# Start-up token sums of the first super-block: sharing of work and semaphore counts between the Pool and Vector engines

A Trainium2 kernel in raw Bass, reviewed for correctness before it was run.

## The reference

~~~python
import numpy as np
import jax
import jax.numpy as jnp
def _softmax(x, axis=-1):
    return jax.nn.softmax(x, axis=axis)
def _gelu(x):
    return jax.nn.gelu(x, approximate=True)
def _silu(x):
    return jax.nn.silu(x)
def _sigmoid(x):
    return jax.nn.sigmoid(x)
def _layernorm(x, axis=-1, eps=1e-05):
    m = jnp.mean(x, axis=axis, keepdims=True)
    v = jnp.var(x, axis=axis, keepdims=True)
    return (x - m) / jnp.sqrt(v + eps)
def _scatter_add(tgt, idx, src, axis=0):
    return tgt.at[idx].add(src)
def _segment_sum(src, seg, n):
    return jax.ops.segment_sum(src, seg, n)
kernel_name = 'mk_cond_resid_d2_seqx_r2_223f79'
def setup_inputs(seed: int=0):
    np.random.seed(seed)
    _w = jnp.asarray
    def _rec_inputs():
        import jax
        import jax.numpy as jnp
        _rk = jax.random.key(seed)
        x = -0.0003929 + 0.9999 * jax.random.normal(jax.random.fold_in(_rk, 1), (2, 2048, 512), jnp.float32)
        _lenS = 2048 - jax.random.randint(jax.random.fold_in(_rk, 7), (2,), 0, max(1, 2048 // 4) + 1, jnp.int32)
        _lenS2 = 2048 - jax.random.randint(jax.random.fold_in(_rk, 8), (2,), 0, max(1, 2048 // 4) + 1, jnp.int32)
        itok_B_0_2 = jax.random.randint(jax.random.fold_in(_rk, 11), (2,), 0, 3, jnp.int32)
        itok_B_0_63 = jax.random.randint(jax.random.fold_in(_rk, 12), (2,), 0, 64, jnp.int32)
        return (x, itok_B_0_2, itok_B_0_63)
    x, itok_B_0_2, itok_B_0_63 = _rec_inputs()
    def _L0_cond_setup():
        import jax, jax.numpy as jnp
        import numpy as np
        B, S, D, F, E = (8, 1024, 512, 2048, 5)
        def _dense(x, wi_, wo_):
            return jax.nn.relu(x @ wi_) @ wo_
        key = jax.random.key(seed)
        ks = jax.random.split(key, 9)
        sc = 0.02
        return {'hidden_states': jax.random.normal(ks[0], (B, S, D), jnp.float32), 'type_label': jax.random.randint(ks[1], (B,), 0, E, jnp.int32), 'wi': jax.random.normal(ks[2], (E, D, F), jnp.float32) * sc, 'wo': jax.random.normal(ks[3], (E, F, D), jnp.float32) * sc, 'swi': jax.random.normal(ks[4], (2, D, F), jnp.float32) * sc, 'swo': jax.random.normal(ks[5], (2, F, D), jnp.float32) * sc, 'g1': jax.random.normal(ks[6], (3 * D, D), jnp.float32) * sc, 'g2': jax.random.normal(ks[7], (D, 3), jnp.float32) * sc}
    _L0_cond_all = _L0_cond_setup()
    _L0_cond_in = {k: v for k, v in _L0_cond_all.items() if k in ('wi', 'wo', 'swi', 'swo', 'g1', 'g2')}
    del _L0_cond_all
    def _L1_cond_setup():
        import jax, jax.numpy as jnp
        import numpy as np
        NUM_CATEGORIES = 64
        INPUT_DIM = 512
        HIDDEN_DIM = 512
        B = 128
        S = 64
        key = jax.random.key(seed)
        kx, kc, kw = jax.random.split(key, 3)
        x = jax.random.normal(kx, (B, S, INPUT_DIM), dtype=jnp.float32)
        cat_ids = jax.random.randint(kc, (B,), 0, NUM_CATEGORIES, dtype=jnp.int32)
        W = 0.02 * jax.random.normal(kw, (NUM_CATEGORIES, INPUT_DIM, HIDDEN_DIM), dtype=jnp.float32)
        b = jnp.zeros((NUM_CATEGORIES, HIDDEN_DIM), dtype=jnp.float32)
        return {'x': x, 'cat_ids': cat_ids, 'W': W, 'b': b}
    _L1_cond_all = _L1_cond_setup()
    _L1_cond_in = {k: v for k, v in _L1_cond_all.items() if k in ('W', 'b')}
    del _L1_cond_all
    return {'x': x, 'itok_B_0_2': itok_B_0_2, 'itok_B_0_63': itok_B_0_63, 'L0_cond_wi': _L0_cond_in['wi'], 'L0_cond_wo': _L0_cond_in['wo'], 'L0_cond_swi': _L0_cond_in['swi'], 'L0_cond_swo': _L0_cond_in['swo'], 'L0_cond_g1': _L0_cond_in['g1'], 'L0_cond_g2': _L0_cond_in['g2'], 'L1_cond_W': _L1_cond_in['W'], 'L1_cond_b': _L1_cond_in['b']}
def reference(x, itok_B_0_2, itok_B_0_63, L0_cond_wi, L0_cond_wo, L0_cond_swi, L0_cond_swo, L0_cond_g1, L0_cond_g2, L1_cond_W, L1_cond_b):
    import jax
    import jax.numpy as jnp
    def _L0_cond_ref(hidden_states, type_label, wi, wo, swi, swo, g1, g2):
        import jax, jax.numpy as jnp
        import numpy as np
        B, S, D, F, E = (8, 1024, 512, 2048, 5)
        def _dense(x, wi_, wo_):
            return jax.nn.relu(x @ wi_) @ wo_
        x = hidden_states
        s0 = _dense(x, swi[0], swo[0])
        s1 = _dense(x, swi[1], swo[1])
        wi_sel = wi[type_label]
        wo_sel = wo[type_label]
        h = jax.nn.relu(jnp.einsum('bsd,bdf->bsf', x, wi_sel))
        eo = jnp.einsum('bsf,bfd->bsd', h, wo_sel)
        gate_in = jnp.concatenate([eo[:, 0], s0[:, 0], s1[:, 0]], axis=-1)
        w = jax.nn.softmax(jax.nn.relu(gate_in @ g1) @ g2, axis=-1)
        w = w[:, :, None, None]
        return eo * w[:, 0] + s0 * w[:, 1] + s1 * w[:, 2]
    def _L1_cond_ref(x, cat_ids, W, b):
        import jax, jax.numpy as jnp
        import numpy as np
        NUM_CATEGORIES = 64
        INPUT_DIM = 512
        HIDDEN_DIM = 512
        B = 128
        S = 64
        selected_W = W[cat_ids]
        selected_b = b[cat_ids]
        out = jnp.einsum('bsd,bdh->bsh', x, selected_W) + selected_b[:, None, :]
        return out
    x = x + _L0_cond_ref(x, itok_B_0_2, L0_cond_wi, L0_cond_wo, L0_cond_swi, L0_cond_swo, L0_cond_g1, L0_cond_g2)
    x = x + _L1_cond_ref(x, itok_B_0_63, L1_cond_W, L1_cond_b)
    return x
_drawn_inputs = setup_inputs
def setup_inputs(seed=0):
    import zlib
    import numpy as np
    out = dict(_drawn_inputs(seed))
    spreads = {'L1_cond_b': (0.0, 0.1)}
    factors = {'L0_cond_g1': 8.0, 'L0_cond_g2': 8.0}
    for name, (base, spread) in spreads.items():
        noise = np.random.default_rng([zlib.crc32(name.encode()), seed]).standard_normal(out[name].shape)
        drawn = base * np.exp(spread * noise) if base else spread * noise
        out[name] = jnp.asarray(drawn.astype(out[name].dtype))
    for name, factor in factors.items():
        out[name] = (out[name] * factor).astype(out[name].dtype)
    return out
~~~

## The kernel before

This version failed with a semaphore race:

~~~text
SemaphoreRace: Pool (I-3249) increments semaphore 108:token_sums_T3_T2_T1 from 2 to 3 and is not ordered after DVE (I-8452)'s wait for it >= 1, which can be met by DVE (I-8449) (incremented it to 1) and also by this update: on hardware the wait may pass after either.
~~~

Parts that the change does not touch are left out, as marked.

~~~python
from contextlib import ExitStack
import concourse.bass as bass
from concourse import mybir
F32 = mybir.dt.float32
F32R = mybir.dt.float32r
I32 = mybir.dt.int32
ALU = mybir.AluOpType
ACT = mybir.ActivationFunctionType
AX_X = mybir.AxisListType.X
P = 128
D = 512
KD = D // P
TB = 512
NBATCH, SEQ = 2, 2048
SUPERS = NBATCH * SEQ // (2 * TB)
NETS = 3
GF = 256
HB = 256
STEPS_NET = 4
STEPS_SUPER = NETS * STEPS_NET
STEPS = SUPERS * STEPS_SUPER
HALVES = 2 * STEPS
GATE_PART = [1, 2, 0]
PRODUCTS = 7
UP_BANK = [0, 2, 1, 0, 1, 2, 1]
UP_ANEW = [True, True, False, False, False, False, False]
EARLY = 3
DN_PAIR = [0, 0, 1, 0, 1, 0, 1]
DN_ANEW = [True, False, False, True, False, False, False]
SUM_OF = [None, 0, 1, 3, 3, 1, 2]
SUMS = 4
SUM_LAST = [1, 5, 6, 4]
BEGINS = {1: 1, 2: 2, 3: 3, 6: 4}
ADDS = PRODUCTS - 1
UP_RAW = {0: 0, 3: 1, 5: 3}
DN_RAW = {0: 0, 1: 1, 5: 3}
DN_SUM = {4: 0, 2: 1, 3: 2, 6: 3}
WD_SLOTS = 4
HI_ORDER = [0, 1, 3, 2, 6, 4, 5]
LO_ORDER = [0, 1, 2, 6, 3, 4, 5]
T_COUNT = [(1, 2, 3, 4), (1, 2, 4, 3)]
# ... lines 42 to 53 left out
SETS = (NETS + 1) * STEPS_NET
FIRST_OF_SET = {weight_set(N): N for N in range(STEPS) if prepared(N)}
PREP = [sum(prepared(i) for i in range(N)) for N in range(STEPS + 1)]
PREP_HALF = [sum(prepared_half(i) for i in range(n)) for n in range(HALVES + 1)]
def down_of(N, i):
    return PRODUCTS * N + i
LAST = [0, 1, 3, 2, 5, 4, 6]
LAST_ANEW = [True, False, True, False, False, False, True]
# ... lines 62 to 67 left out
KEPT = [[sum(prepared(e // PRODUCTS) and e % WD_SLOTS == r for e in range(f)) for f in range(PRODUCTS * STEPS + 1)]
        for r in range(WD_SLOTS)]
LOADED = [[sum(not prepared(e // PRODUCTS) and e % WD_SLOTS == r for e in range(f))
# ... lines 71 to 79 left out
BEGUN = [sum(begins(i) for i in range(N)) for N in range(STEPS + 1)]
SPILLS = [sum(spilled(i) for i in range(N)) for N in range(STEPS + 1)]
# ... lines 82 to 86 left out
X_ORDER = [0, 1, 2, 3, 4, 5, 6]
X_ORDER_FIRST = [0, 6, 3, 1, 2, 4, 5]
def x_index(s, i):
    return (X_ORDER if s > 0 else X_ORDER_FIRST).index(i)
PLAIN = [(0, 0, 0, 0), (2, 1, 0, 3), (0, 0, 4, 1), (2, 1, 4, 2), (1, 3, 6, 1), (3, 5, 6, 2), (1, 3, 3, 0), (3, 5, 3, 3)]
PLAIN_WEIGHTS = [(0, 0), (2, 1), (1, 3), (3, 5)]
B12_USED = 3
XADD_BEFORE = {(STEPS - 2, 1): 1, (STEPS - 3, 5): 2, (STEPS - 3, 6): 3, (STEPS - 2, 3): 4}
MIX_SUPERS = SUPERS - 1
SLICES = 4
# ... lines 97 to 106 left out
def build(nc, xT, expert_id, category_id, wi, wo, swi, swo, g1, g2, W, bias, out):
# ... lines 108 to 111 left out
    wu_kept = nc.dram_tensor("wu_kept", [2 * SETS, P, PRODUCTS, 2, HB], F32, kind="Internal").ap()
    wd_kept = nc.dram_tensor("wd_kept", [SETS, PRODUCTS, P, 2, 2, HB], F32, kind="Internal").ap()
    sums_kept = nc.dram_tensor("sums_kept", [SUPERS, NETS, P, SUMS, 2, TB], F32, kind="Internal").ap()
    ctx = ExitStack()
    with ctx:
        def sem(name):
            return ctx.enter_context(nc.semaphore(name))
# ... lines 119 to 128 left out
        KB = 1024
        XH = sb("XH", [P, PRODUCTS, 2 * TB], F32R)
        xl_at = place[0]
        XL = sb("XL", [P, PRODUCTS, 2 * TB], F32R)
        XT = sb("XT", [P, PRODUCTS, 2 * TB], F32, at=xl_at)
        hh_at = place[0]
        HH = sb("HH", [P, PRODUCTS, 2, TB], F32R)
        TOUT = sb("TOUT", [P, 2 * SLICES, D], F32, at=hh_at)
        hl_at = place[0]
        HL = sb("HL", [P, PRODUCTS, 2, TB], F32R)
        HT = sb("HT", [P, PRODUCTS, 2, TB], F32, at=hl_at)
        WS = sb("WS", [P, 4, 2, HB], F32R, at=hh_at + 5 * 4 * KB)
        SR = sb("SR", [P, 4, HB], F32, at=hl_at + 5 * 4 * KB)
        WU = sb("WU", [P, PRODUCTS, 2, HB], F32R)
        WD = sb("WD", [P, WD_SLOTS, 2, 2, HB], F32R)
# ... lines 144 to 146 left out
        ACC = sb("ACC", [P, SUMS, 2, TB])
        r_at = place[0]
        PUR = sb("PUR", [P, 2, 4, HB], F32, at=r_at)
        PUS = sb("PUS", [P, 4, HB], F32, at=r_at + 8 * KB)
        PDR = sb("PDR", [P, 4, 2, HB], F32, at=r_at + 12 * KB)
        PDS = sb("PDS", [P, 4, 2, HB], F32, at=r_at + 20 * KB)
# ... lines 153 to 155 left out
        MB = sb("MB", [P, 2, SUMS, 2 * P], F32, at=r_at + 16 * KB)
        G1c = sb("G1c", [P, KD, D], F32, at=r_at + 16 * KB)
        MX = sb("MX", [P, 2, KD, P], F32, at=r_at + 28 * KB)
        MXL = sb("MXL", [P, 2, KD, P], F32R, at=r_at + 28 * KB)
        MXH = sb("MXH", [P, 2, KD, P], F32R, at=r_at + 32 * KB)
        OUT = sb("OUT", [P, 2, D], F32, at=r_at + 36 * KB)
        XF = sb("XF", [P, SUMS, 2 * TB], F32, at=r_at + 16 * KB)
        XS = sb("XS", [P, 3, 2 * TB], F32, at=r_at + 28 * KB)
# ... lines 164 to 180 left out
        ups_all = ctx.enter_context(nc.psum_tensor("ups", [P, 3, TB], F32))
        ups = [ups_all[:, j, :] for j in range(3)]
        aps = ctx.enter_context(nc.psum_tensor("aps", [P, TB], F32))
        rps = [ctx.enter_context(nc.psum_tensor(f"rps{j}", [P, 2, TB], F32)) for j in range(2)]
# ... lines 185 to 188 left out
        s_xs = [sem(f"tokens_loaded_{j}") for j in range(4)]
        s_xT = sem("token_sums_T3_T2_T1")
        s_x4 = sem("token_sum_T4")
        s_xhi = sem("token_high_parts")
# ... lines 193 to 265 left out
        def _(sp):
# ... lines 267 to 271 left out
            def blocks_up(n, experts):
                N = n // 2
# ... lines 274 to 304 left out
                                 WS[:, 2 * q:2 * q + 2, :, :].bitcast(F32)).then_inc(s_wsk, 16)
            def keep_down(N, i):
                r = down_of(N, i) % WD_SLOTS
                sp.wait_ge(s_wld, PRODUCTS * PREP[N] + i + 1)
                sp.dma_start(wd_kept[weight_set(N), i, :, :, :, :],
                             WD[:, r, :, :, :].bitcast(F32)).then_inc(s_wdk[r], 16)
            def load_up(n, i):
                late = int(i >= EARLY)
                sp.wait_ge(s_up, PRODUCTS * (n - 1) + i + 1)
                sp.wait_ge(s_wuk[late], 16 * PREP_HALF[n])
                if weight_set(n // 2) == 0 and n % 2 == 0:
                    sp.wait_ge(s_wsk, 32)
                sp.dma_start(WU[:, i, :, :].bitcast(F32),
                             wu_kept[2 * weight_set(n // 2) + n % 2, :, i, :, :]).then_inc(s_wu[i], 16)
            def load_down(N, i):
                e = down_of(N, i)
                r = e % WD_SLOTS
                sp.wait_ge(s_dn, e - WD_SLOTS + 1)
                if KEPT[r][e]:
                    sp.wait_ge(s_wdk[r], 16 * KEPT[r][e])
                made = down_of(FIRST_OF_SET[weight_set(N)], product_at(N, i))
                sp.wait_ge(s_wdk[made % WD_SLOTS], 16 * (KEPT[made % WD_SLOTS][made] + 1))
                sp.dma_start(WD[:, r, :, :, :].bitcast(F32),
                             wd_kept[weight_set(N), product_at(N, i), :, :, :, :]).then_inc(s_wd[r], 16)
            def spill(N, j):
                sp.wait_ge(s_acc, add_count(N, SUM_LAST[j]))
                net = net_of(N) if super_of(N) % 2 == 0 else 0
                sp.dma_start(sums_kept[super_of(N), net, :, j, :, :], ACC[:, j, :, :]).then_inc(s_spill[j], 16)
            def load_tokens(s, j):
                k, h = ((0, 0), (1, 0), (1, 1), (0, 1))[j]
                if j < 3:
                    if s > 0:
                        sp.wait_ge(s_xlo, PRODUCTS * s)
                        sp.wait_ge(s_gpart, KD * (3 * (s // 2) + (2 if s % 2 else 0)))
                        if s > 1:
                            sp.wait_ge(s_out, 16 * SLICES * (s - 1))
                    dst = XS[:, j, :]
                elif s > 0:
                    sp.wait_ge(s_up, PRODUCTS * (2 * STEPS_SUPER * s - 1) + 4)
                    dst = XT[:, 3, :]
                else:
                    dst = first_B21
                sp.dma_start(dst, xT[s, :, k, h, :]).then_inc(s_xs[j], 16)
            def load_g1(b, j):
                if j == 0:
                    sp.wait_ge(s_xlo, PRODUCTS * (2 * b + 1))
                    if b > 0:
                        sp.wait_ge(s_out, 16 * SLICES * 2 * b)
                elif j == 1:
                    sp.wait_ge(s_gpart, KD * (3 * b + 1))
                else:
                    sp.wait_ge(s_wld, PRODUCTS * PREP[STEPS_SUPER * (2 * b + 1)])
                sp.dma_start((G1c if j == 2 else G1)[:, :, :], g1_v[GATE_PART[j], :, :, :]).then_inc(s_g1, 16)
            def mix_sums(s, c, net):
                k = mix_loads(s, c) + net
                if c == 0 and net == 0:
                    for j in range(SUMS):
                        sp.wait_ge(s_spill[j], 16 * SPILLS[STEPS_SUPER * (s + 1)])
                    sp.wait_ge(s_wld, PRODUCTS * PREP[STEPS_SUPER * (s + 1)])
                    sp.wait_ge(s_gpart, KD * 3 * (s // 2 + 1))
                if k >= 2:
                    sp.wait_ge(s_ms, k - 1)
                src = sums_kept[s, net, :, :, :, c * P:(c + 1) * P].rearrange("p i b t -> p (i b) t")
                sp.dma_start(MB[:, k % 2, :, :].rearrange("p i (b t) -> p (i b) t", b=2),
                             src).then_inc(s_mb[k % 2], 16)
            def mix_tokens(s, c):
                if c == 0:
                    sp.wait_ge(s_xlo, PRODUCTS * (s + 2))
                else:
                    sp.wait_ge(s_ops, 2 * (SLICES * s + c))
                for k in range(2):
                    sp.dma_start(MX[:, k, :, :],
                                 xT[s, :, k, :, :].rearrange("p h (b t) -> p (h b) t", b=2)[:, :, c * P:(c + 1) * P]
                                 ).then_inc(s_mx, 16)
            def load_category(b, cats):
                sp.wait_ge(s_wlu, 4 * PREP_HALF[2 * STEPS_SUPER * (2 * b + 1)])
                sp.wait_ge(s_wld, PRODUCTS * PREP[STEPS_SUPER * (2 * b + 1)])
                sp.dma_start(Wc[:, :, :], W_v[cats[b], :, :, :]).then_inc(s_wc, 16)
                if b > 0:
                    sp.wait_ge(s_oev, 2 * SLICES * 2 * b)
                sp.dma_start(bias_bc[:, :], bias[bass.ds(cats[b], 1), :].to_broadcast([P, D])).then_inc(s_bias, 16)
            def store(s, c):
                sp.wait_ge(s_oev, 2 * (SLICES * s + c + 1))
                sp.dma_start(out_blk[s, c, :, :, :], OUT[:, :, :]).then_inc(s_out, 16)
            load_tokens(0, 0)
            blocks_up(0, None)
            load_tokens(0, 1)
            load_tokens(0, 2)
            sp.dma_start(ids[:, 0:2], expert_id.rearrange("(a n) -> a n", a=1)).then_inc(s_ids, 16)
            sp.dma_start(ids[:, 2:4], category_id.rearrange("(a n) -> a n", a=1)).then_inc(s_ids, 16)
            load_tokens(0, 3)
            blocks_up(1, None)
            blocks_down(0, None)
            sp.dma_start(g2s[:, :, :], g2_v).then_inc(s_g2, 16)
            keep_first(0)
            keep_first(1)
            sp.wait_ge(s_ids, 32)
            experts = [sp.value_load(ids[0:1, b:b + 1], min_val=0, max_val=wi.shape[0] - 1) for b in range(NBATCH)]
            cats = [sp.value_load(ids[0:1, 2 + b:3 + b], min_val=0, max_val=W.shape[0] - 1) for b in range(NBATCH)]
            blocks_up(2, experts)
            keep_up(1, 0)
            keep_up(1, 1)
            blocks_up(3, experts)
            keep_up(2, 0)
            keep_first_sums()
            keep_down(0, 0)
            keep_down(0, 1)
            for m in range(STEPS):
                N, d = m + 1, m
                a, b = 2 * N, 2 * N + 1
                rel = m % STEPS_SUPER
                s = super_of(m)
                for i in range(PRODUCTS):
                    if i == 5 and m >= 0 and rel == STEPS_SUPER - 2 and s < SUPERS - 1:
                        load_tokens(s + 1, 3)
                    if i == 0 and prepared_half(a):
                        keep_up(a, 1)
                    if i == 0 and prepared_half(a + 2):
                        blocks_up(a + 2, experts)
                    if i == 2 and prepared_half(b):
                        keep_up(b, 0)
                    if i == 4 and prepared_half(b):
                        keep_up(b, 1)
                    if i == 4 and prepared_half(b + 2):
                        blocks_up(b + 2, experts)
                    if i == 5 and prepared_half(b + 1):
                        keep_up(b + 1, 0)
                    for j in (2 * i, 2 * i + 1):
                        n = a + j // PRODUCTS
                        if n + 1 < HALVES and not prepared_half(n + 1):
                            load_up(n + 1, j % PRODUCTS)
                    e = down_of(*place_of(m, i)) + WD_SLOTS
                    if e >= 0 and e // PRODUCTS < STEPS and not prepared(e // PRODUCTS):
                        load_down(e // PRODUCTS, e % PRODUCTS)
                    past, which = place_of(m, i - 1)
                    if past >= 0 and spilled(past):
                        for j in range(SUMS):
                            if SUM_LAST[j] == which:
                                spill(past, j)
                    for k in made_after(past, which):
                        keep_down(k // PRODUCTS, k % PRODUCTS)
                    if i == 3 and prepared(N) and N > 0:
                        blocks_down(N, experts)
                    if True:
                        for ms, c, stage in mix_stages(m, int(i >= 4)):
                            if i == 2 * (ms % 2) and stage == 0 and c == 0:
                                mix_tokens(ms, c)
                                for net in range(min(2, mix_nets(ms))):
                                    mix_sums(ms, c, net)
                            if ms % 2 == 0:
                                if stage == 0 and i == (5 if c % 2 else 3):
                                    mix_sums(ms, c, 2)
                                if stage == 1 and c + 1 < SLICES:
                                    if i in (0, 4):
                                        mix_sums(ms, c + 1, 0)
                                    if i in (2, 6):
                                        mix_sums(ms, c + 1, 1)
                            elif stage == 0 and i in (2, 6) and c + 1 < SLICES:
                                mix_sums(ms, c + 1, 0)
                            if stage == 2 and i in (3, 6):
                                store(ms, c)
                                if c + 1 < SLICES:
                                    mix_tokens(ms, c + 1)
                        if s % 2 == 0 and i == 2 and rel == 7:
                            load_g1(s // 2, 0)
                        if s % 2 == 0 and i == 6 and rel == 8:
                            load_g1(s // 2, 1)
                        if s % 2 == 0 and i == 5 and rel == STEPS_SUPER - 1:
                            load_g1(s // 2, 2)
                        if rel == 10 and i == 2 and s < SUPERS - 1:
                            for j in range(3):
                                load_tokens(s + 1, j)
                        if s % 2 == 1 and rel == 0 and i == 2:
                            load_category(s // 2, cats)
                        if m == STEPS - 4 and i == 1:
                            sp.wait_ge(s_ops, 2 * SLICES * MIX_SUPERS)
                            for k in range(2):
                                sp.dma_start(XF[:, 2 * k:2 * k + 2, :], xT[SUPERS - 1, :, k, :, :]).then_inc(s_xtail, 16)
            for q in range(2 * SLICES):
                sp.wait_ge(s_oev, 2 * SLICES * MIX_SUPERS + q + 1)
                sp.dma_start(out_blk[SUPERS - 1, q % SLICES, :, q // SLICES, :],
                             TOUT[:, q, :]).then_inc(s_out, 16)
            sp.wait_ge(s_out, 16 * (SLICES * MIX_SUPERS + 2 * SLICES))
        def token_sum(eng, s, which):
            last = PRODUCTS * (2 * STEPS_SUPER * s - 1)
            if s > 0:
                eng.wait_ge(s_up, last + (1, 2, 4, 5)[which] + 1)
            if which == 0:
                eng.wait_ge(s_xs[1], 16 * (s + 1))
                eng.wait_ge(s_xs[2], 16 * (s + 1))
                dst, p, q, op = XT[:, 1, :], XS[:, 2, :], XS[:, 1, :], ALU.subtract
            elif which == 1:
                eng.wait_ge(s_xs[0], 16 * (s + 1))
                eng.wait_ge(s_xT, 3 * s + 1)
                dst, p, q, op = XT[:, 2, :] if s > 0 else first_T2, XT[:, 1, :], XS[:, 0, :], ALU.add
            elif which == 2:
                for j in (0, 1):
                    eng.wait_ge(s_xs[j], 16 * (s + 1))
                if s == 0:
                    eng.wait_ge(s_up, B12_USED)
                dst, p, q, op = XT[:, 4, :], XS[:, 1, :], XS[:, 0, :], ALU.subtract
            else:
                eng.wait_ge(s_xs[3], 16 * (s + 1))
                eng.wait_ge(s_xT, 3 * s + 2)
                dst, p, q, op = XT[:, 5, :], XT[:, 3, :], XT[:, 2, :], ALU.subtract
                if s == 0:
                    p, q = first_B21, first_T2
            eng.tensor_tensor(dst, p, q, op).then_inc(s_x4 if which == 3 else s_xT, 1)
        def hidden_sum(eng, N, half, which):
            before = PRODUCTS * (N - 1)
            h11, h12, h22 = (hid[:, q, half, :] for q in range(3))
            if N > 0:
                eng.wait_ge(s_dn, before + (3, 2, 4, 5)[which] + 1)
            elif which == 3:
                eng.wait_ge(s_wsl, 2)
            if which == 0:
                eng.wait_ge(s_relu, 4 * (2 * N + half) + 4)
                dst, p, q, op = HT[:, 3, half, :], h22, h12, ALU.subtract
            elif which == 1:
                eng.wait_ge(s_T[half], 4 * N + T_COUNT[half][0])
                dst, p, q, op = HT[:, 2, half, :], HT[:, 3, half, :], h11, ALU.add
            elif which == 2:
                dst, p, q, op = HT[:, 4, half, :], h12, h11, ALU.subtract
            else:
                eng.wait_ge(s_T[half], 4 * N + T_COUNT[half][1])
                dst, p, q, op = HT[:, 5, half, :], HT[:, 1, half, :], HT[:, 2, half, :], ALU.subtract
            eng.tensor_tensor(dst, p, q, op).then_inc(s_T[half], 1)
        x_from = [(XS, 0, (0, 0), (0, 0)), (XT, 1, (1, 0), (2, 0)), (XT, 2, (2, 0), (0, 1)), (XT, 3, (0, 0), (0, 1)),
                  (XT, 4, (3, 0), (0, 0)), (XT, 5, (0, 1), (0, 0)), (XS, 2, (0, 0), (0, 0))]
        def x_source(s, i):
            if s == 0 and i in (2, 3):
                return first_T2 if i == 2 else first_B21
            return x_from[i][0][:, x_from[i][1], :]
        x_loaded = {0: 0, 3: 3, 6: 2}
        TAIL = [(0, None), (1, None), (3, None), (2, 0), (2, 1)]
        tail_banks = [aps[:, :], ups[2], ups[0], ups[1], rps[1][:, 0, :], rps[1][:, 1, :], rps[0][:, 0, :], rps[0][:, 1, :]]
        def tail_part(t, j, h):
            toks = slice(0, TB) if h is None else slice(2 * P * h, 2 * P * (h + 1))
            return t[:, j, :].rearrange("p (b t) -> p b t", b=2)[:, :, toks]
        @block.gpsimd
        def _(pool):
            def up_sums(n):
                k = 4 * (PREP_HALF[n] - 1)
                A11, A12, A21, A22 = (PUR[:, n % 2, q, :] for q in range(4))
                pool.wait_ge(s_pu[n % 2], 16 * (PREP_HALF[n] // 2 + 1))
                if PREP_HALF[n] > 0:
                    pool.wait_ge(s_wlu, 4 * PREP_HALF[n])
                pool.tensor_tensor(PUS[:, 2, :], A21, A22, ALU.add).then_inc(s_Su, 1)
                pool.tensor_tensor(PUS[:, 0, :], A11, A21, ALU.subtract).then_inc(s_Su, 1)
                pool.wait_ge(s_Su, k + 1)
                pool.tensor_tensor(PUS[:, 1, :], PUS[:, 2, :], A11, ALU.subtract).then_inc(s_Su, 1)
                pool.wait_ge(s_Su, k + 3)
                pool.tensor_tensor(PUS[:, 3, :], A12, PUS[:, 1, :], ALU.subtract).then_inc(s_Su, 1)
            def first_up_sums():
                A11, A12, A21, A22 = (PUR[:, 0, q, :] for q in range(4))
                pool.wait_ge(s_pu[0], 16)
                pool.tensor_tensor(SR[:, 2, :], A21, A22, ALU.add).then_inc(s_S0, 1)
                pool.tensor_tensor(SR[:, 0, :], A11, A21, ALU.subtract).then_inc(s_S0, 1)
                pool.wait_ge(s_S0, 1)
                pool.tensor_tensor(SR[:, 1, :], SR[:, 2, :], A11, ALU.subtract).then_inc(s_S0, 1)
                pool.wait_ge(s_S0, 3)
                pool.tensor_tensor(SR[:, 3, :], A12, SR[:, 1, :], ALU.subtract).then_inc(s_S0, 1)
            def down_sums(N, late):
                k = 4 * PREP[N]
                A11, A12, A21, A22 = (PDR[:, q, :, :] for q in range(4))
                if late:
                    pool.tensor_tensor(PDS[:, 2, :, :], A11, A21, ALU.subtract).then_inc(s_Sd, 1)
                    pool.wait_ge(s_Sd, k + 2)
                    pool.tensor_tensor(PDS[:, 3, :, :], A12, PDS[:, 1, :, :], ALU.subtract).then_inc(s_Sd, 1)
                    return
                pool.wait_ge(s_pd, 16 * (PREP[N] + 1))
                if PREP[N] > 0:
                    pool.wait_ge(s_wld, PRODUCTS * PREP[N])
                pool.tensor_tensor(PDS[:, 0, :, :], A21, A22, ALU.add).then_inc(s_Sd, 1)
                pool.wait_ge(s_Sd, k + 1)
                pool.tensor_tensor(PDS[:, 1, :, :], PDS[:, 0, :, :], A11, ALU.subtract).then_inc(s_Sd, 1)
            def category_identity(b):
                pool.wait_ge(s_wc, 16 * (b + 1))
                for k in range(KD):
                    diag = Wc[:, k, k * P:(k + 1) * P]
                    pool.tensor_tensor(diag, diag, ident[:, :], ALU.add).then_inc(s_wci, 1)
            pool.memset(ones[:, :], 1.0).then_inc(s_ones, 1)
            pool.memset(ident[:, :], 0.0).then_inc(s_idz, 1)
            pool.wait_ge(s_idz, 1)
            pool.affine_select(out=ident[:, :], in_=ident[:, :], compare_op=ALU.not_equal, fill=1.0,
                               base=0, pattern=[[-1, P]], channel_multiplier=1).then_inc(s_ident, 1)
            pool.wait_ge(s_ident, 1)
            up_sums(1)
            first_up_sums()
            token_sum(pool, 0, 2)
            token_sum(pool, 0, 3)
            up_sums(2)
            hidden_sum(pool, 0, 0, 0)
            hidden_sum(pool, 0, 0, 1)
            down_sums(0, False)
            down_sums(0, True)
            hidden_sum(pool, 0, 0, 2)
            for m in range(STEPS):
                N, d = m + 1, m
                hidden_sum(pool, d, 0, 3)
                if prepared_half(2 * N + 1):
                    up_sums(2 * N + 1)
                if prepared_half(2 * N + 2):
                    up_sums(2 * N + 2)
                if N < STEPS:
                    hidden_sum(pool, N, 0, 0)
                    hidden_sum(pool, N, 0, 1)
                if prepared(N):
                    down_sums(N, False)
                if N < STEPS:
                    hidden_sum(pool, N, 0, 2)
                if prepared(N):
                    down_sums(N, True)
                if m in (STEPS_SUPER, 3 * STEPS_SUPER):
                    category_identity(m // (2 * STEPS_SUPER))
        @block.scalar
        def _(act):
            def token_high(s, i):
                if s > 0:
                    act.wait_ge(s_up, PRODUCTS * (2 * STEPS_SUPER * s - 1) + i + 1)
                _, _, (sums, fourth), _ = x_from[i]
                if sums:
                    act.wait_ge(s_xT, 3 * s + sums)
                elif fourth:
                    act.wait_ge(s_x4, s + 1)
                else:
                    act.wait_ge(s_xs[x_loaded[i]], 16 * (s + 1))
                act.activation(XH[:, i, :], x_source(s, i), ACT.Copy).then_inc(s_xhi, 1)
            def up_high(n, late):
                if n > 0:
                    act.wait_ge(s_up, PRODUCTS * (n - 1) + (PRODUCTS if late else EARLY))
                if PREP_HALF[n] > 0:
                    act.wait_ge(s_wuk[late], 16 * PREP_HALF[n])
                act.wait_ge(s_Su, 4 * (PREP_HALF[n] - 1) + (4 if late else 3))
                if late:
                    act.activation(WU[:, 3:6:2, 0, :], PUR[:, n % 2, 1:4:2, :], ACT.Copy).then_inc(s_whu, 1)
                    act.activation(WU[:, 4:7:2, 0, :], PUS[:, 2:4, :], ACT.Copy).then_inc(s_whu, 1)
                else:
                    act.activation(WU[:, 0, 0, :], PUR[:, n % 2, 0, :], ACT.Copy).then_inc(s_whu, 1)
                    act.activation(WU[:, 1:3, 0, :], PUS[:, 0:2, :], ACT.Copy).then_inc(s_whu, 1)
            def down_high(N, i):
                e = down_of(N, i)
                r = e % WD_SLOTS
                if e >= WD_SLOTS:
                    act.wait_ge(s_dn, e - WD_SLOTS + 1)
                if KEPT[r][e]:
                    act.wait_ge(s_wdk[r], 16 * KEPT[r][e])
                if i in DN_RAW:
                    act.wait_ge(s_pd, 16 * (PREP[N] + 1))
                    src = PDR[:, DN_RAW[i], :, :]
                else:
                    act.wait_ge(s_Sd, 4 * PREP[N] + DN_SUM[i] + 1)
                    src = PDS[:, DN_SUM[i], :, :]
                act.activation(WD[:, r, :, 0, :], src, ACT.Copy).then_inc(s_whd, 1)
            def first_product(n):
                act.wait_ge(s_up, PRODUCTS * n + 1)
                if n > 1:
                    act.wait_ge(s_relu, 4 * n)
                    act.wait_ge(s_ev, 2 * (n - 2) + 1)
                else:
                    act.wait_ge(s_warm, 1)
                act.activation(ups[1][:, :], ups[0][:, :], ACT.Copy).then_inc(s_p1, 1)
            def seventh_product(n):
                act.wait_ge(s_up, PRODUCTS * n + 2)
                if n > 1:
                    act.wait_ge(s_ev, 2 * (n - 2) + 1)
                act.activation(w[:, :], ups[2][:, :], ACT.Copy).then_inc(s_w, 1)
            def chain(n):
                act.wait_ge(s_up, PRODUCTS * n + 3)
                if n > 1:
                    act.wait_ge(s_ev, 2 * (n - 1))
                act.activation(u[:, :], ups[1][:, :], ACT.Copy).then_inc(s_u, 1)
            def relu_11(n):
                N, half = n // 2, n % 2
                act.wait_ge(s_up, PRODUCTS * n + 4)
                if N > 0:
                    act.wait_ge(s_T[half], 4 * (N - 1) + T_COUNT[half][2])
                    act.wait_ge(s_hlo, PRODUCTS * (N - 1) + 1)
                act.activation(hid[:, 0, half, :], ups[0][:, :], ACT.Relu).then_inc(s_relu, 1)
            def relu_22(n):
                act.wait_ge(s_ev, 2 * (n - 1) + 1)
                act.activation(hid[:, 2, n % 2, :], hid[:, 2, n % 2, :], ACT.Relu).then_inc(s_relu, 1)
            def relu_21(n):
                act.wait_ge(s_ev, 2 * n)
                act.activation(HT[:, 1, n % 2, :], HT[:, 1, n % 2, :], ACT.Relu).then_inc(s_relu, 1)
            def relu_12(n):
                N, half = n // 2, n % 2
                act.wait_ge(s_up, PRODUCTS * n + 7)
                if N > 0:
                    act.wait_ge(s_T[half], 4 * (N - 1) + T_COUNT[half][2])
                act.activation(hid[:, 1, half, :], ups[1][:, :], ACT.Relu).then_inc(s_relu, 1)
            def hidden_high(N, i):
                relus = 4 * (2 * N + 1)
                if i in (0, 6):
                    act.wait_ge(s_relu, relus + (1 if i == 0 else 2))
                    if N > 0:
                        act.wait_ge(s_dn, PRODUCTS * (N - 1) + i + 1)
                    src = hid[:, 0 if i == 0 else 2, :, :]
                else:
                    if i == 1:
                        act.wait_ge(s_relu, relus + 3)
# ... lines 706 to 906 left out
        def _(dve):
            def token_low(s, i):
# ... lines 909 to 912 left out
                if sums:
                    dve.wait_ge(s_xT, 3 * s + sums)
                if fourth:
                    dve.wait_ge(s_x4, s + 1)
# ... lines 917 to 964 left out
            def add_tokens(j):
                N = STEPS - 3
# ... lines 967 to 992 left out
            def gate_partial(b, net, j):
# ... lines 994 to 996 left out
                G = G1c if net == 2 else G1
# ... lines 998 to 1022 left out
            def mix_add(s, c, net):
# ... lines 1024 to 1030 left out
                X = MX[:, :, :, :].rearrange("p k d t -> p (k d t)")
                Y = MB[:, k % 2, :, :].rearrange("p i t -> p (i t)")
# ... lines 1033 to 1253 left out
        def _(pe):
# ... lines 1255 to 1260 left out
            def up(n, i):
                N = n // 2
# ... lines 1263 to 1401 left out
_INS = ["x", "itok_B_0_2", "itok_B_0_63", "L0_cond_wi", "L0_cond_wo", "L0_cond_swi", "L0_cond_swo",
        "L0_cond_g1", "L0_cond_g2", "L1_cond_W", "L1_cond_b"]
def kernel(**inputs):
# ... lines 1405 to 1419 left out
    for name in _INS:
        a = _np.ascontiguousarray(laid_out[name])
        arrays[f"in_{name}_dram"] = a
        args.append(nc.dram_tensor(f"in_{name}_dram", a.shape, _mybir.dt.from_np(a.dtype), kind="ExternalInput").ap())
    out = nc.dram_tensor("out_dram", inputs["x"].shape, _mybir.dt.float32, kind="ExternalOutput").ap()
# ... lines 1425 to 1428 left out
~~~

## The change

The kernel forms four sums of token blocks (T1 to T4) for a seven-product fast matrix scheme. In the first super-block the Vector engine makes T1 and T2, while Pool makes T3 and T4. T1, T2 and T3 share one counting semaphore, `s_xT`, whose readers expect the fixed order 1, 2, 3. The change makes Pool's T3 follow the first two counts, so that each value of the counter stands for one particular sum.

~~~diff
--- before.py
+++ after.py
@@ -501,8 +501,9 @@
                 for j in (0, 1):
                     eng.wait_ge(s_xs[j], 16 * (s + 1))
                 if s == 0:
                     eng.wait_ge(s_up, B12_USED)
+                    eng.wait_ge(s_xT, 2)
                 dst, p, q, op = XT[:, 4, :], XS[:, 1, :], XS[:, 0, :], ALU.subtract
             else:
                 eng.wait_ge(s_xs[3], 16 * (s + 1))
                 eng.wait_ge(s_xT, 3 * s + 2)
~~~

## The check

The check is the build for the chip, then a run in the instruction-level simulator with its race detector on. The run must end, and the outputs must be finite and agree with the reference within bounds. The ways it can end:

A. it passes
B. a data race: two accesses to the same memory (SBUF, PSUM or DRAM) that nothing orders, a PSUM bank conflict among them
C. a semaphore race: a wait that different increments can meet, or an increment or clear that is not ordered with a wait and can change what the wait sees
D. deadlock or hang: instructions wait on each other for ever, whether the build finds the cycle, the simulator stops, or the run times out
E. NaN or inf turns up in an output or on the way
F. wrong values: finite, but they differ from the reference by more than the check allows
G. a read of memory that was never written or still holds another tile's data, or an access out of bounds
H. the build refuses the kernel: no space, an operand or instruction that the hardware rules do not allow, or a check of the builder such as low-precision accumulation
I. the chip stops the program with an error

## The review, before the run

**Counter `s_xT`, first super-block.** The tool message shows the increments as DVE to 1 (I-8449), then to 2, then Pool I-3249 to 3. Before the change Pool's T3 waited only for `s_xs[0]`, `s_xs[1]` and `s_up >= B12_USED`. None of these follows from T1 or T2. Pool could therefore have supplied count 1, and T2's wait `s_xT >= 3*s + 1` could have passed with T1 unwritten.

With `eng.wait_ge(s_xT, 2)` the chain is:
- T1 raises the count to 1.
- T2 waits for 1 and raises it to 2.
- T3 waits for 2 and raises it to 3.

Pool's update now comes after the flagged wait, if that wait belongs to T2 as its position suggests. In any case it comes after both DVE updates.

**Other waits on the same counter.**
- `token_high` on ACT waits for `3*s + sums`, with sums 1, 2 and 3 for X slots 1, 2 and 4; `token_low` on DVE waits for it only for slot 1, with sums 2.
- ACT's waits for 1 and 2 need not precede Pool's update. That update is now ordered behind the updates that meet them, so only T1 can supply 1 and only T2 can supply 2.
- The waits for 3 are met by Pool alone.
- T4 on Pool waits for 2, which the new wait already covers.

**Later super-blocks.** The visible Pool stream makes sums only for s = 0, so the later ones must come from DVE, in code not shown. For s = 1, `last` is 7 * 23 = 161, so T1 waits for `s_up >= 163`. PE must by then have used the first super-block's operands, which follow the waits for 3. The update from 3 to 4 is therefore ordered. `s_x4` passes from Pool to DVE with the same separation. The literal 2 sits under `s == 0`, which is right because 3*s is 0 there.

**Deadlock.** A cycle would need DVE to depend on T3 before finishing T2.
- The failing run had DVE at 2 before Pool's update, so DVE reaches 2 without T3.
- `X_ORDER_FIRST = [0, 6, 3, 1, 2, 4, 5]` puts slot 4 after slots 1 and 2.
- Pool's next call, T4, already waited for `s_xT >= 2` before `up_sums(2)`. The new wait only moves that stall forward by one instruction.

**Memory.**
- T3 writes `XT[:, 4, :]`, which shares bytes with `XL[:, 4, :]`. The `PLAIN` table reads X slot 4 in entries 2 and 3, so that slot appears to hold B12 during half 0.
- `s_up >= 3` must cover entry 3. Eight plain products against seven counts fits if the first adds no count. The PE code is not shown, so this remains an inference. The change does not weaken the wait.
- T3's inputs `XS[:, 0]` and `XS[:, 1]` are covered by 16 counts each. Their region is refilled only after waits on `s_xlo`, which for a full first super-block follow `token_low(0, 4)`.
- T4 reads `first_T2` after count 2, as before.

**Neighbouring start-up code.**
- `hidden_sum` uses one `s_T` semaphore per half. The visible Pool calls are all half 0, so they show no second case of shared counting.
- `HT[:, 5]` shares bytes with `SR` and is guarded by `s_wsl >= 2`.
- `s_relu` counts four per half, which agrees with `4 * (2 * N + half) + 4`.
- `s_ev` starts at half 1, and `relu_22(1)` waits for 1, which is consistent.

**Shapes, numerics, build.** The operation, operands and dtypes are unchanged. One more Pool wait adds no operand or space.

**Least trust.** The plain-product start-up deserves the least trust, namely the link between `B12_USED`, the eight plain products and the reuse of slot 4. The earlier run stopped almost at its beginning. Everything after that point in this version is therefore unproved by it, and the PE and most DVE code is not visible. A second ordering fault there is the main way to fail.

Chances: A 64%, B 11%, C 10%, D 4%, E 1%, F 6%, G 2%, H 1%, I 1%.

Forecast: A

## The result

The version passed the check. It also gave the right result on a Trainium2 chip.

## Why

The two versions differ by one line, and the runs decide what it does. Without `eng.wait_ge(s_xT, 2)` the race detector stopped the kernel on `token_sums_T3_T2_T1`. With it the check passes.

**The counter.** Two engines add to `s_xT` in the first super-block. The message shows DVE's I-8449 raising it to 1 and Pool's I-3249 raising it from 2 to 3. Pool's T3 used to wait only for `s_xs[0]`, `s_xs[1]` and `s_up >= B12_USED`, and none of these follows from T1 or T2. The order 1, 2, 3 was thus an accident of timing, and Pool could have supplied the first count.

Now T1 gives 1. T2 waits for `3 * s + 1`, which is 1, and gives 2. T3 waits for 2 and gives 3. Each value stands for one sum, so every reader that waits for `3*s + sums` knows which bytes are ready. Readers on ACT need not wait before Pool's update, because Pool can no longer be the one that meets a wait for 1 or 2.

**The bytes at stake.** T2 reads `XT[:, 1, :]`, which T1 writes. Both run on DVE, but program order alone does not protect this read. The Trainium skill, "VectorE: DVE Perf Modes", reports stale reads between consecutive Vector instructions without a semaphore. The wait for 1 is therefore the real guard, and a count from T3 would have let T2 pass it too early.

**No cycle.** In Pool's code T3 stands directly before T4, `token_sum(pool, 0, 2)` and then `token_sum(pool, 0, 3)`. T4 already waited for `3 * s + 2`, which is 2 here. In the old version, however, T1 and T3 together could meet that wait, so Pool's later work is now held for T2 where before it need not have been. What rules out a cycle is that DVE reaches 2 without T3.

For `s == 0`, T1 and T2 themselves wait for the token loads `s_xs[0]` to `s_xs[2]` and, in T2, for T1's count. `load_tokens` issues those loads without a wait of its own. The failing run also shows the counter at 2 before Pool's update.

**Small slips that would have broken it (not run).**
- A wait for 1 would let T3 and T2 race for count 2. A reader of T2 that waits for 2 could then pass on T3's count and read `first_T2` too soon.
- A wait for 3 could never be met, because T3 itself is the third count. Pool would stop there.
- The wait placed in the T4 branch alone changes nothing, since that branch already waits for 2 and T3 comes first.

**Later super-blocks.** The Pool stream calls `token_sum` only with `s = 0`, so the literal 2 inside `if s == 0` is the right number. For `s = 1`, T1 waits for `s_up >= 7 * 23 + 1 + 1 = 163`, which keeps the count of 4 far behind the first super-block's sums. The pass agrees with this.

**What is not settled.** The message does not say whether I-8452 is T2 or another DVE instruction waiting for 1. The link between `B12_USED = 3` and the reuse of X slot 4 held in the run that passed, but its count rests on matmul code that is left out.

## On a chip

A simulator pass shows that the order is enforced in the simulator's model, and leaves open whether the chip's timing and arithmetic agree. Here the result states that the version also gave the right result on a Trainium2 chip, so that question is answered for the inputs of that run. No repeated chip runs or other inputs are shown.

## The review in hindsight

The review was right. The deciding step was the chain "T3 waits for 2 and raises it to 3", together with the remark that ACT's waits for 1 and 2 need not precede Pool's update because only T1 and T2 can now meet them. That closes the race whichever instruction I-8452 is.

It also closed the deadlock question with a good fact: the failing run had the counter at 2 before Pool's update. That T4 on the same engine already waited for 2 is weaker support, because in the old version T3's own count could help to meet that wait.

One thing was left unsaid. The review noted that T2's wait could have passed "with T1 unwritten", but did not say why that matters when T1 and T2 run on the same engine. Program order does not make that read safe, so the wait for 1 carries the dependency. The 36% left for failure reflected mainly the unseen start-up code, and the check found no second fault there.

## What to carry to other kernels

When two engines add to one counting semaphore and readers take each value to mean one particular result, each increment must be ordered after the one before it, across engines by a wait such as this one. A run in which the counts happened to come in the right order does not prove the order, as the detector's message on this kernel shows. When such a wait is added, check that the producers of the earlier counts do not depend on the delayed one. A wait for the same count just behind it on the same engine does not settle this, because before the change the delayed increment could itself help to meet that wait.
